# First full raw-Bass version of a two-layer GNN (softmax aggregation, then edge-gated attention, each with residual and layer norm) on one core

A Trainium2 kernel in raw Bass, reviewed for correctness before it was run.

## The reference

~~~python
import numpy as np
import jax
import jax.numpy as jnp
def _softmax(x, axis=-1):
    return jax.nn.softmax(x, axis=axis)
def _gelu(x):
    return jax.nn.gelu(x, approximate=True)
def _silu(x):
    return jax.nn.silu(x)
def _sigmoid(x):
    return jax.nn.sigmoid(x)
def _layernorm(x, axis=-1, eps=1e-05):
    m = jnp.mean(x, axis=axis, keepdims=True)
    v = jnp.var(x, axis=axis, keepdims=True)
    return (x - m) / jnp.sqrt(v + eps)
def _scatter_add(tgt, idx, src, axis=0):
    return tgt.at[idx].add(src)
def _segment_sum(src, seg, n):
    return jax.ops.segment_sum(src, seg, n)
kernel_name = 'mk_gnn_resnorm_d2_gnn_r8_7e9587'
def setup_inputs(seed: int=0):
    np.random.seed(seed)
    _w = jnp.asarray
    def _rec_inputs():
        import jax
        import jax.numpy as jnp
        _gk = jax.random.key(seed)
        x = -0.0001006 + 1 * jax.random.normal(jax.random.fold_in(_gk, 1), (12500, 96), jnp.float32)
        _s = jax.random.randint(jax.random.fold_in(_gk, 2), (100000,), 0, 12500, jnp.int32)
        _d = jax.random.randint(jax.random.fold_in(_gk, 3), (100000,), 0, 12500, jnp.int32)
        _loop = jnp.arange(12500, dtype=jnp.int32)
        src = jnp.concatenate([_s, _d, _loop])
        dst = jnp.concatenate([_d, _s, _loop])
        _o = jnp.argsort(dst, stable=True)
        src = src[_o]
        dst = dst[_o]
        edge_attr_96 = 5.93493e-05 + 1.00006 * jax.random.normal(jax.random.fold_in(_gk, 12), (212500, 96), jnp.float32)
        return (x, src, dst, edge_attr_96)
    x, src, dst, edge_attr_96 = _rec_inputs()
    def _L0_gnn_setup():
        import jax, jax.numpy as jnp
        import numpy as np
        EPS = 1e-07
        BETA = 1.0
        key = jax.random.key(seed)
        k1, k2, k3, k4 = jax.random.split(key, 4)
        N, E, D_IN, D_OUT = (6250, 100000, 96, 96)
        feat = jax.random.normal(k1, (N, D_IN), dtype=jnp.float32)
        src = jax.random.randint(k2, (E,), 0, N, dtype=jnp.int32)
        dst = jax.random.randint(k3, (E,), 0, N, dtype=jnp.int32)
        W = jax.random.normal(k4, (D_IN, D_OUT), dtype=jnp.float32) / np.sqrt(D_IN)
        b = jnp.zeros((D_OUT,), dtype=jnp.float32)
        return {'feat': feat, 'src': src, 'dst': dst, 'W': W, 'b': b}
    _L0_gnn_all = _L0_gnn_setup()
    _L0_gnn_in = {k: v for k, v in _L0_gnn_all.items() if k in ('W', 'b')}
    del _L0_gnn_all
    def _L1_gnn_setup():
        import jax, jax.numpy as jnp
        import numpy as np
        N_NODES = 6250
        N_EDGES = 100000
        IN_DIM = 96
        NUM_HEADS = 8
        HEAD_DIM = IN_DIM // NUM_HEADS
        key = jax.random.key(seed)
        ks = jax.random.split(key, 11)
        s = 1.0 / np.sqrt(IN_DIM)
        return {'x': jax.random.normal(ks[0], (N_NODES, IN_DIM), dtype=jnp.float32), 'edge_index': jax.random.randint(ks[1], (2, N_EDGES), 0, N_NODES, dtype=jnp.int64), 'edge_attr': jax.random.normal(ks[2], (N_EDGES, IN_DIM), dtype=jnp.float32), 'Wq': jax.random.normal(ks[3], (IN_DIM, IN_DIM), dtype=jnp.float32) * s, 'bq': jax.random.normal(ks[4], (IN_DIM,), dtype=jnp.float32) * s, 'Wk': jax.random.normal(ks[5], (IN_DIM, IN_DIM), dtype=jnp.float32) * s, 'bk': jax.random.normal(ks[6], (IN_DIM,), dtype=jnp.float32) * s, 'We': jax.random.normal(ks[7], (IN_DIM, IN_DIM), dtype=jnp.float32) * s, 'be': jax.random.normal(ks[8], (IN_DIM,), dtype=jnp.float32) * s, 'Wv': jax.random.normal(ks[9], (IN_DIM, IN_DIM), dtype=jnp.float32) * s, 'bv': jax.random.normal(ks[10], (IN_DIM,), dtype=jnp.float32) * s}
    _L1_gnn_all = _L1_gnn_setup()
    _L1_gnn_in = {k: v for k, v in _L1_gnn_all.items() if k in ('Wq', 'bq', 'Wk', 'bk', 'We', 'be', 'Wv', 'bv')}
    del _L1_gnn_all
    return {'x': x, 'src': src, 'dst': dst, 'edge_attr_96': edge_attr_96, 'L0_gnn_W': _L0_gnn_in['W'], 'L0_gnn_b': _L0_gnn_in['b'], 'L1_gnn_Wq': _L1_gnn_in['Wq'], 'L1_gnn_bq': _L1_gnn_in['bq'], 'L1_gnn_Wk': _L1_gnn_in['Wk'], 'L1_gnn_bk': _L1_gnn_in['bk'], 'L1_gnn_We': _L1_gnn_in['We'], 'L1_gnn_be': _L1_gnn_in['be'], 'L1_gnn_Wv': _L1_gnn_in['Wv'], 'L1_gnn_bv': _L1_gnn_in['bv']}
def reference(x, src, dst, edge_attr_96, L0_gnn_W, L0_gnn_b, L1_gnn_Wq, L1_gnn_bq, L1_gnn_Wk, L1_gnn_bk, L1_gnn_We, L1_gnn_be, L1_gnn_Wv, L1_gnn_bv):
    import jax
    import jax.numpy as jnp
    def _L0_gnn_ref(feat, src, dst, W, b):
        import jax, jax.numpy as jnp
        import numpy as np
        EPS = 1e-07
        BETA = 1.0
        N = feat.shape[0]
        m = jax.nn.relu(feat[src]) + EPS
        logits = BETA * m
        seg_max = jax.ops.segment_max(logits, dst, num_segments=N)
        ex = jnp.exp(logits - seg_max[dst])
        denom = jax.ops.segment_sum(ex, dst, num_segments=N)
        a = ex / denom[dst]
        msg = jax.ops.segment_sum(a * m, dst, num_segments=N)
        feats = feat + msg
        return feats @ W + b
    def _L1_gnn_ref(x, edge_index, edge_attr, Wq, bq, Wk, bk, We, be, Wv, bv):
        import jax, jax.numpy as jnp
        import numpy as np
        N_NODES = 6250
        N_EDGES = 100000
        IN_DIM = 96
        NUM_HEADS = 8
        HEAD_DIM = IN_DIM // NUM_HEADS
        N = x.shape[0]
        H, D = (NUM_HEADS, HEAD_DIM)
        Q_h = (x @ Wq + bq).reshape(N, H, D)
        K_h = (x @ Wk + bk).reshape(N, H, D)
        V_h = (x @ Wv + bv).reshape(N, H, D)
        E = (edge_attr @ We + be).reshape(-1, H, D)
        src_idx = edge_index[0]
        dst_idx = edge_index[1]
        src = K_h[src_idx]
        dest = Q_h[dst_idx]
        score = src * dest / jnp.sqrt(jnp.asarray(D, x.dtype))
        score = score * E
        score = jnp.exp(jnp.clip(score.sum(-1, keepdims=True), -5.0, 5.0))
        msg = V_h[src_idx] * score
        wV = jax.ops.segment_sum(msg, dst_idx, num_segments=N)
        Z = jax.ops.segment_sum(score, dst_idx, num_segments=N)
        h_out = wV / (Z + 1e-06)
        return h_out.reshape(N, H * D)
    edge_index = jnp.stack([src, dst])
    x = _layernorm(x + _L0_gnn_ref(x, src, dst, L0_gnn_W, L0_gnn_b), axis=-1)
    x = _layernorm(x + _L1_gnn_ref(x, edge_index, edge_attr_96, L1_gnn_Wq, L1_gnn_bq, L1_gnn_Wk, L1_gnn_bk, L1_gnn_We, L1_gnn_be, L1_gnn_Wv, L1_gnn_bv), axis=-1)
    return x
_drawn_inputs = setup_inputs
def setup_inputs(seed=0):
    import zlib
    import numpy as np
    out = dict(_drawn_inputs(seed))
    spreads = {'L0_gnn_b': (0.0, 0.1)}
    factors = {}
    for name, (base, spread) in spreads.items():
        noise = np.random.default_rng([zlib.crc32(name.encode()), seed]).standard_normal(out[name].shape)
        drawn = base * np.exp(spread * noise) if base else spread * noise
        out[name] = jnp.asarray(drawn.astype(out[name].dtype))
    for name, factor in factors.items():
        out[name] = (out[name] * factor).astype(out[name].dtype)
    return out
~~~

## The kernel

A first version; none has passed the check yet.

The kernel walks the dst-sorted edges as (edge tile, node tile) steps. A step table built on the chip from each edge tile's last destination gives the pairs. Each step gathers source rows by indirect DMA, builds a one-hot of relative destinations, and scatters with a matmul into SBUF-resident sums addressed by a register. The first layer replaces the segment max by a global max, so one node table of exp and exp·m is enough. The second layer takes Q by a transposed one-hot matmul and the edge projection by its own matmul, software-pipelined one group ahead over PE, ACT, DVE, Pool and SP.

~~~python
from contextlib import ExitStack
import concourse.bass as bass
from concourse import mybir
from concourse.alu_op_type import AluOpType as ALU
FP32 = mybir.dt.float32
I32 = mybir.dt.int32
U16 = mybir.dt.uint16
BF16 = mybir.dt.bfloat16
ACT = mybir.ActivationFunctionType
AX = mybir.AxisListType
DVE_ENGINE = mybir.EngineType.DVE
PE_ENGINE = mybir.EngineType.PE
SP_ENGINE = mybir.EngineType.SP
P = 128
NODES, EDGES, D, HEADS = 12500, 212500, 96, 8
HD = D // HEADS
NT = -(-NODES // P)
ET = -(-EDGES // P)
LAST_ROWS = NODES - (NT - 1) * P
G = 4
RING = 4
BODY = G * RING
TURNS = -(-(ET + NT - 1) // BODY)
SCOLS = -(-((TURNS + 1) * BODY) // P)
STEPS = SCOLS * P
W0 = 2 * D
W1 = D + HEADS
PAIRS = NT // 2
BLOCKS = 7
BT = NT // BLOCKS
EPS_MSG, EPS_LN, EPS_Z, CLIP = 1e-7, 1e-5, 1e-6, 5.0
def build(nc, x, ids, dst_last, edge_t, w0, wqkv, we, out):
    ctx = ExitStack()
    with ctx:
        def sb(name, shape, dt=FP32):
            return ctx.enter_context(nc.sbuf_tensor(name, shape, dt))
        def ps(name, shape, dt=FP32):
            return ctx.enter_context(nc.psum_tensor(name, shape, dt))
        def sem(name):
            return ctx.enter_context(nc.semaphore(name))
        table0 = nc.dram_tensor("table0", (NT * P, W0), FP32, kind="Internal").ap()
        table1 = nc.dram_tensor("table1", (NT * P, 2 * D), FP32, kind="Internal").ap()
        steps_dram = nc.dram_tensor("steps_dram", (4, STEPS), I32, kind="Internal").ap()
        xs = sb("xs", [P, NT, D])
        sums = sb("sums", [P, NT * W0])
        qs = sb("qs", [P, NT * D])
        rows = sb("rows", [P, RING, G, W0])
        onehot = sb("onehot", [P, RING, G, P])
        score = sb("score", [P, G, HEADS])
        idx = sb("idx", [P, RING, G], I32)
        src_t = sb("src_t", [P, STEPS], U16)
        rel_t = sb("rel_t", [P, STEPS], BF16)
        step_tab = sb("step_tab", [4, STEPS], I32)
        iota_n = sb("iota_n", [P, P])
        ident = sb("ident", [P, P])
        w0_sb = sb("w0_sb", [D + 1, D])
        wqkv_sb = sb("wqkv_sb", [D + 1, 3 * D])
        we_sb = sb("we_sb", [D + 1, D])
        xt = sb("xt", [D + 1, 2, P])
        stage = sb("stage", [P, 2, D])
        stat = sb("stat", [P, 2, NT])
        gmax = sb("gmax", [P, 2])
        used = [0]
        def carve(home, shape, dt=FP32, parts=P):
            n = 1
            for c in shape:
                n *= c
            t = home[0:parts, used[0]:used[0] + n]
            used[0] += n
            if dt != FP32:
                t = t.bitcast(dt)
            if len(shape) == 2:
                t = t.rearrange("p (a b) -> p a b", b=shape[1])
            if len(shape) == 3:
                t = t.rearrange("p (a b c) -> p a b c", b=shape[1], c=shape[2])
            return t
        ids_g = carve(qs, [SCOLS, 2 * P], I32)
        rel_s = carve(qs, [SCOLS, P])
        src_s = carve(qs, [SCOLS, P])
        hit = carve(qs, [ET])
        small = carve(qs, [5, SCOLS])
        pack = carve(qs, [4, SCOLS])
        pack_i = carve(qs, [P], I32, 4 * SCOLS)
        step_i = carve(qs, [SCOLS], I32)
        iota_p = carve(qs, [P], I32)
        iota_s = carve(qs, [SCOLS], I32)
        assert used[0] <= NT * D
        last_i = rows[:, :, :, :].rearrange("p a b c -> p (a b c)")[:, 0:ET].bitcast(I32)
        end_step = onehot[:, :, :, :].rearrange("p a b c -> p (a b c)")[:, 0:ET]
        used[0] = NT * W1
        ea = carve(sums, [RING, G, P], parts=D + 1)
        onehot_t = carve(sums, [2, G, P])
        vals = carve(sums, [2, G, W1])
        prod = carve(sums, [G, D])
        iota_e = carve(sums, [ET], I32)
        assert used[0] <= NT * W0
        sums0 = sums[:, :].rearrange("p (k c) -> p k c", c=W0)
        sums1 = sums[:, 0:NT * W1].rearrange("p (k c) -> p k c", c=W1)
        kv_ring = rows[:, :, 0:2, :]
        sq = sums0[:, :, 0:D]
        sq1 = qs[:, :].rearrange("p (k c) -> p k c", c=D)
        feat = sq1
        ps_a = ps("ps_a", [P, 2, 2, 256])
        ps_a2 = ps("ps_a2", [P, 2, 2, 256])
        ps_sum0 = [ps_a, ps_a2]
        ps_t = ps("ps_t", [P, G, P])
        ps_x = [ps("ps_x0", [P, G, P]), ps("ps_x1", [P, G, P])]
        ps_misc = ps("ps_misc", [P, 4 * P])
        ps_e = [ps_a[:, 0].rearrange("p a b -> p (a b)")[:, 0:G * D], ps_a[:, 1].rearrange("p a b -> p (a b)")[:, 0:G * D]]
        ps_q = [ps_a2[:, 0].rearrange("p a b -> p (a b)")[:, 0:G * D], ps_a2[:, 1].rearrange("p a b -> p (a b)")[:, 0:G * D]]
        ps_sum1 = [ps_x[b][:, :, 0:W1] for b in range(2)]
        s_in = sem("s_in")
        s_x = sem("s_x")
        s_iota = sem("s_iota")
        s_dve = sem("s_dve")
        s_step = sem("s_step")
        s_ids = sem("s_ids")
        s_tin = sem("s_tin")
        s_tps = sem("s_tps")
        s_tcp = sem("s_tcp")
        s_pack = sem("s_pack")
        s_tab = sem("s_tab")
        s_gm = sem("s_gm")
        s_gall = sem("s_gall")
        s_gneg = sem("s_gneg")
        s_exp0 = sem("s_exp0")
        s_t0 = sem("s_t0")
        s_t0w = sem("s_t0w")
        s_slot = sem("s_slot")
        s_rows = [sem(f"s_rows{r}") for r in range(RING)]
        s_hot = sem("s_hot")
        s_sum = sem("s_sum")
        s_feat = sem("s_feat")
        s_xps = sem("s_xps")
        s_xt = sem("s_xt")
        s_h = sem("s_h")
        s_res = sem("s_res")
        s_cent = sem("s_cent")
        s_sq = sem("s_sq")
        s_var = sem("s_var")
        s_std = sem("s_std")
        s_x1 = sem("s_x1")
        s_fst = sem("s_fst")
        s_yst = sem("s_yst")
        s_yps = sem("s_yps")
        s_yt = sem("s_yt")
        s_qkv = sem("s_qkv")
        s_qcp = sem("s_qcp")
        s_kvcp = sem("s_kvcp")
        s_kvw = [sem(f"s_kvw{r}") for r in range(2)]
        s_slot1 = sem("s_slot1")
        s_rows1 = [sem(f"s_rows1_{r}") for r in range(RING)]
        s_ea = [sem(f"s_ea{r}") for r in range(RING)]
        s_hot1 = sem("s_hot1")
        s_tr = sem("s_tr")
        s_ones = sem("s_ones")
        s_trc = sem("s_trc")
        s_eu = sem("s_eu")
        s_qe = sem("s_qe")
        s_add = sem("s_add")
        s_add1 = sem("s_add1")
        s_mid = sem("s_mid")
        s_clip = sem("s_clip")
        s_exp1 = sem("s_exp1")
        s_vals = sem("s_vals")
        s_sum1 = sem("s_sum1")
        s_cent1 = sem("s_cent1")
        s_sq1 = sem("s_sq1")
        s_var1 = sem("s_var1")
        s_std1 = sem("s_std1")
        s_y = sem("s_y")
        s_out = sem("s_out")
        nodes = "(k p) c -> p k c"
        why = "the step table is clamped to the tiles when it is made"
        def step_values(engine, row, at, top):
            return nc.values_load_multi_w_load_instructions(
                step_tab[row:row + 1, bass.ds(at, G)], engines=[engine], min_val=0, max_val=top,
                skip_runtime_bounds_check_because=why)[1]
        block = ctx.enter_context(nc.Block())
        @block.sync
        def _(sp):
            sp.dma_start(last_i, dst_last.to_broadcast([P, ET])).then_inc(s_in, 16)
            sp.dma_start(xs[:, :, :], x.rearrange(nodes, p=P)).then_inc(s_x, 16)
            sp.dma_start(w0_sb[:, :], w0).then_inc(s_in, 16)
            sp.dma_start(wqkv_sb[:, :], wqkv).then_inc(s_in, 16)
            sp.dma_start(we_sb[:, :], we).then_inc(s_in, 16)
            sp.wait_ge(s_pack, 1)
            sp.dma_start(steps_dram.rearrange("q (j s) -> (q j) s", s=P), pack_i).then_inc(s_tab, 16)
            sp.wait_ge(s_tab, 16)
            sp.dma_start(step_tab[:, :], steps_dram).then_inc(s_tab, 16)
            for b in range(BLOCKS):
                sp.wait_ge(s_t0, b + 1)
                sp.dma_start(table0[b * BT * P:(b + 1) * BT * P].rearrange(nodes, p=P),
                             sums0[:, b * BT:(b + 1) * BT]).then_inc(s_t0w, 16)
            sp.wait_ge(s_kvcp, 1)
            sp.dma_start(table1[0:2 * P].rearrange(nodes, p=P), kv_ring[:, 0]).then_inc(s_kvw[0], 16)
            with sp.Fori(0, (PAIRS - 1) // 2) as i:
                for b in range(2):
                    sp.wait_ge(s_kvcp, i * 2 + (2 + b))
                    sp.dma_start(table1[bass.ds(i * (4 * P) + (2 + 2 * b) * P, 2 * P)].rearrange(nodes, p=P),
                                 kv_ring[:, (1 + b) % 2]).then_inc(s_kvw[(1 + b) % 2], 16)
            def load_edges(at, r):
                for u, tile in enumerate(step_values(SP_ENGINE, 3, at, ET - 1)):
                    sp.dma_start(ea[0:D, r, u, :],
                                 edge_t[bass.ds(tile, 1)].rearrange("a c e -> (a c) e")).then_inc(s_ea[r], 16)
            sp.wait_ge(s_var, 1)
            for r in range(RING):
                load_edges(r * G, r)
            with sp.Fori(0, TURNS) as i:
                for r in range(RING):
                    sp.wait_ge(s_eu, i * RING + (r + 1))
                    load_edges(i * BODY + (BODY + r * G), r)
            for b in range(BLOCKS):
                sp.wait_ge(s_y, b + 1)
                full = BT if b < BLOCKS - 1 else BT - 1
                sp.dma_start(out[b * BT * P:(b * BT + full) * P].rearrange(nodes, p=P),
                             xs[:, b * BT:b * BT + full]).then_inc(s_out, 16)
            sp.dma_start(out[(NT - 1) * P:NODES], xs[0:LAST_ROWS, NT - 1]).then_inc(s_out, 16)
            sp.wait_ge(s_out, 16 * (BLOCKS + 1))
            for r in range(RING):
                sp.wait_ge(s_ea[r], 16 * G * (TURNS + 1))
        @block.gpsimd
        def _(pool):
            pool.iota(iota_e, pattern=[[1, ET]], base=0, channel_multiplier=0).then_inc(s_iota, 1)
            pool.iota(iota_p, pattern=[[1, P]], base=0, channel_multiplier=0).then_inc(s_iota, 1)
            pool.iota(iota_s, pattern=[[P, SCOLS]], base=0, channel_multiplier=1).then_inc(s_iota, 1)
            pool.wait_ge(s_iota, 3)
            pool.memset(xt[D:D + 1, :, :], 1.0).then_inc(s_iota, 1)
            pool.wait_ge(s_iota, 4)
            pool.memset(ident[:, :], 1.0).then_inc(s_iota, 1)
            pool.wait_ge(s_iota, 5)
            pool.affine_select(out=ident[:, :], in_=ident[:, :], compare_op=ALU.is_equal, fill=0.0,
                               base=0, pattern=[[-1, P]], channel_multiplier=1).then_inc(s_iota, 1)
            pool.wait_ge(s_step, 1)
            for j in range(SCOLS):
                pool.indirect_dma_start(out=ids_g[:, j, :], out_offset=None, in_=ids,
                                        in_offset=bass.IndirectOffsetOnAxis(ap=step_i[:, j:j + 1], axis=0)
                                        ).then_inc(s_ids, 16)
            pool.wait_ge(s_gm, 1)
            pool.partition_all_reduce(gmax[:, 1:2], gmax[:, 0:1], P, bass.bass_isa.ReduceOp.max).then_inc(s_gall, 1)
            pool.wait_ge(s_t0w, 16 * BLOCKS)
            with pool.Fori(0, TURNS) as i:
                for r in range(RING):
                    pool.wait_ge(s_slot, i * RING + (r + 1))
                    pool.nop(nofuse=True)
                    for u in range(G):
                        pool.indirect_dma_start(out=rows[:, r, u, :], out_offset=None, in_=table0,
                                                in_offset=bass.IndirectOffsetOnAxis(ap=idx[:, r, u:u + 1], axis=0)
                                                ).then_inc(s_rows[r], 16)
            def stage_features(t, s_ready, s_staged, s_used):
                pool.wait_ge(s_ready, 1)
                pool.tensor_copy(stage[:, :, :], t[:, 0:2, :]).then_inc(s_staged, 1)
                with pool.Fori(1, PAIRS) as i:
                    pool.wait_ge(s_used, i)
                    pool.nop(nofuse=True)
                    pool.tensor_copy(stage[:, :, :], t[:, bass.ds(i * 2, 2), :]).then_inc(s_staged, 1)
            stage_features(feat, s_feat, s_fst, s_xps)
            stage_features(xs, s_x1, s_yst, s_yps)
            pool.wait_ge(s_kvw[0], 16 * ((PAIRS + 1) // 2))
            pool.wait_ge(s_kvw[1], 16 * (PAIRS // 2))
            pool.wait_ge(s_sq, 1)
            pool.memset(ea[D:D + 1, :, :, :], 1.0).then_inc(s_ones, 1)
            with pool.Fori(0, TURNS) as i:
                for r in range(RING):
                    pool.wait_ge(s_slot1, i * RING + (r + 1))
                    pool.nop(nofuse=True)
                    for u in range(G):
                        pool.indirect_dma_start(out=rows[:, r, u, :], out_offset=None, in_=table1,
                                                in_offset=bass.IndirectOffsetOnAxis(ap=idx[:, r, u:u + 1], axis=0)
                                                ).then_inc(s_rows1[r], 16)
        @block.tensor
        def _(pe):
            pe.wait_ge(s_iota, 6)
            for c in range(2 * SCOLS // 4 + 1):
                if c < 2 * SCOLS // 4:
                    pe.wait_ge(s_tin, 1 + (4 * c >= SCOLS))
                    if c:
                        pe.wait_ge(s_tcp, c)
                    for u in range(4):
                        n = 4 * c + u
                        m = rel_s[:, n, :] if n < SCOLS else src_s[:, n - SCOLS, :]
                        last = nc.tensor.transpose(ps_misc[:, u * P:(u + 1) * P], m, ident[:, :])
                    last.then_inc(s_tps, 1)
                else:
                    pe.wait_ge(s_tcp, c)
                    nc.tensor.transpose(ps_misc[0:4 * SCOLS, 0:P], pack[:, :, :].rearrange("p q j -> p (q j)"),
                                        ident[:, :]).then_inc(s_tps, 1)
            with pe.Fori(0, TURNS) as i:
                for r in range(RING):
                    pe.wait_ge(s_hot, i * RING + (r + 1))
                    pe.wait_ge(s_rows[r], i * (16 * G) + 16 * G)
                    for u in range(G):
                        last = nc.tensor.matmul(ps_sum0[r % 2][:, u // 2, u % 2, 0:W0], onehot[:, r, u, :],
                                                rows[:, r, u, :], start=True, stop=True)
                    last.then_inc(s_sum, 1)
            pe.wait_ge(s_feat, 1)
            with pe.Fori(0, PAIRS) as i:
                pe.wait_ge(s_fst, i + 1)
                for u in range(2):
                    last = nc.tensor.transpose(ps_misc[0:D, u * P:(u + 1) * P], stage[:, u, :], ident[:, :])
                last.then_inc(s_xps, 1)
                pe.wait_ge(s_xt, i + 1)
                for u in range(2):
                    last = nc.tensor.matmul(ps_x[0][:, u, 0:D], xt[:, u, :], w0_sb[:, :], start=True, stop=True)
                last.then_inc(s_h, 1)
                pe.wait_ge(s_res, i + 1)
            pe.wait_ge(s_x1, 1)
            with pe.Fori(0, PAIRS) as i:
                pe.wait_ge(s_yst, i + 1)
                for u in range(2):
                    last = nc.tensor.transpose(ps_misc[0:D, u * P:(u + 1) * P], stage[:, u, :], ident[:, :])
                last.then_inc(s_yps, 1)
                pe.wait_ge(s_yt, i + 1)
                for u in range(2):
                    nc.tensor.matmul(ps_t[:, u, 0:D], xt[:, u, :], wqkv_sb[:, 0:D], start=True, stop=True)
                    last = nc.tensor.matmul(ps_x[u][:, 0:2, :].rearrange("p a b -> p (a b)")[:, 0:2 * D],
                                            xt[:, u, :], wqkv_sb[:, D:3 * D], start=True, stop=True)
                last.then_inc(s_qkv, 1)
                pe.wait_ge(s_qcp, i + 1)
                pe.wait_ge(s_kvcp, i + 1)
            def scores_ahead(at, r, n, turn):
                pe.wait_ge(s_hot1, n)
                for u in range(G):
                    last = nc.tensor.transpose(ps_t[:, u, :], onehot[:, r, u, :], ident[:, :])
                last.then_inc(s_tr, 1)
                pe.wait_ge(s_ea[r], turn)
                for u in range(G):
                    last = nc.tensor.matmul(ps_e[r % 2][:, u * D:(u + 1) * D], ea[:, r, u, :], we_sb[:, :],
                                            start=True, stop=True)
                last.then_inc(s_eu, 1)
                offs = step_values(PE_ENGINE, 2, at, (NT - 1) * D)
                pe.wait_ge(s_trc, n)
                for u in range(G):
                    last = nc.tensor.matmul(ps_q[r % 2][:, u * D:(u + 1) * D], onehot_t[:, r % 2, u, :],
                                            qs[:, bass.ds(offs[u], D)], start=True, stop=True)
                last.then_inc(s_qe, 1)
            def sum_values(r, n):
                pe.wait_ge(s_vals, n)
                for u in range(G):
                    last = nc.tensor.matmul(ps_sum1[r % 2][:, u, :], onehot[:, r, u, :], vals[:, r % 2, u, :],
                                            start=True, stop=True)
                last.then_inc(s_sum1, 1)
            pe.wait_ge(s_tab, 32)
            pe.wait_ge(s_ones, 1)
            scores_ahead(0, 0, 1, 16 * G)
            for r in range(RING):
                if r:
                    sum_values(r - 1, r)
                scores_ahead((r + 1) * G, (r + 1) % RING, r + 2, 16 * G * (1 + (r == RING - 1)))
            with pe.Fori(1, TURNS) as i:
                for r in range(RING):
                    sum_values((r - 1) % RING, i * RING + r)
                    scores_ahead(i * BODY + (r + 1) * G, (r + 1) % RING, i * RING + (r + 2),
                                 i * (16 * G) + 16 * G * (1 + (r == RING - 1)))
            sum_values(RING - 1, TURNS * RING)
        @block.scalar
        def _(act):
            act.wait_ge(s_gneg, 1)
            for b in range(BLOCKS):
                nc.scalar.activation(sums0[:, b * BT:(b + 1) * BT, 0:D], sums0[:, b * BT:(b + 1) * BT, D:W0],
                                     ACT.Exp, bias=gmax[:, 0:1]).then_inc(s_exp0, 1)
            with act.Fori(0, PAIRS) as i:
                act.wait_ge(s_xps, i + 1)
                nc.scalar.copy(xt[0:D, :, :].rearrange("p a b -> p (a b)"), ps_misc[0:D, 0:2 * P]).then_inc(s_xt, 1)
            act.wait_ge(s_cent, 1)
            nc.scalar.activation(sq, xs[:, :, :], ACT.Square).then_inc(s_sq, 1)
            act.wait_ge(s_var, 1)
            nc.scalar.activation(stat[:, 1, :], stat[:, 0, :], ACT.Sqrt).then_inc(s_std, 1)
            def keys_values(i, b):
                act.wait_ge(s_yps, i + 1)
                nc.scalar.copy(xt[0:D, :, :].rearrange("p a b -> p (a b)"), ps_misc[0:D, 0:2 * P]).then_inc(s_yt, 1)
                act.wait_ge(s_qkv, i + 1)
                for u in range(2):
                    last = nc.scalar.copy(kv_ring[:, b, u, :], ps_x[u][:, 0:2, :].rearrange("p a b -> p (a b)")[:, 0:2 * D])
                last.then_inc(s_kvcp, 1)
            keys_values(0, 0)
            keys_values(1, 1)
            def later(i, b, turn):
                act.wait_ge(s_kvw[b], turn)
                keys_values(i, b)
            with act.Fori(1, (PAIRS - 1) // 2) as i:
                for b in range(2):
                    later(i * 2 + b, b, i * 16)
            later(PAIRS - 1, 0, 16 * ((PAIRS - 1) // 2))
            def copy_onehot(b, n):
                act.wait_ge(s_tr, n)
                nc.scalar.copy(onehot_t[:, b, :, :], ps_t[:, :, :]).then_inc(s_trc, 1)
            copy_onehot(0, 1)
            with act.Fori(0, TURNS) as i:
                for r in range(RING):
                    copy_onehot((r + 1) % 2, i * RING + (r + 2))
                    act.wait_ge(s_clip, i * RING + (r + 1))
                    nc.scalar.activation(vals[:, r % 2, :, D:W1], score[:, :, :], ACT.Exp).then_inc(s_exp1, 1)
            act.wait_ge(s_cent1, 1)
            nc.scalar.activation(sq1, xs[:, :, :], ACT.Square).then_inc(s_sq1, 1)
            act.wait_ge(s_var1, 1)
            nc.scalar.activation(stat[:, 1, :], stat[:, 0, :], ACT.Sqrt).then_inc(s_std1, 1)
        @block.vector
        def _(dve):
            chain = [0]
            def link(ins):
                chain[0] += 1
                ins.then_inc(s_dve, 1)
                dve.wait_ge(s_dve, chain[0])
            V = nc.vector
            cnt, kf, pen, kc = small[:, 0, :], small[:, 1, :], small[:, 2, :], small[:, 3, :]
            stepf = small[:, 4, :]
            dve.wait_ge(s_in, 64)
            dve.wait_ge(s_iota, 6)
            link(V.tensor_scalar(last_i, last_i, 7, None, ALU.logical_shift_right))
            link(V.tensor_copy(end_step, iota_e))
            link(V.tensor_tensor(end_step, end_step, last_i, ALU.add))
            V.tensor_copy(iota_n[:, :], iota_p)
            link(V.tensor_copy(stepf, iota_s))
            for j in range(SCOLS):
                link(V.tensor_scalar(hit, end_step, stepf[:, j:j + 1], None, ALU.is_lt, ALU.add, accum_out=cnt[:, j:j + 1]))
            link(V.tensor_tensor(kf, stepf, cnt, ALU.subtract))
            link(V.tensor_scalar(pen, cnt, float(ET), 1.0e6, ALU.is_ge, ALU.mult))
            link(V.tensor_scalar(pack[:, 3, :], cnt, float(ET - 1), None, ALU.min))
            V.tensor_copy(step_i, pack[:, 3, :]).then_inc(s_step, 1)
            link(V.tensor_scalar(kc, kf, float(NT - 1), None, ALU.min))
            V.tensor_scalar(pack[:, 0, :], kc, float(W0), None, ALU.mult)
            V.tensor_scalar(pack[:, 1, :], kc, float(W1), None, ALU.mult)
            V.tensor_scalar(pack[:, 2, :], kc, float(D), None, ALU.mult)
            link(V.tensor_scalar(kf, kf, float(P), None, ALU.mult))
            link(V.tensor_tensor(kf, kf, pen, ALU.add))
            dve.wait_ge(s_x, 16)
            m = sums0[:, :, D:W0]
            link(V.tensor_scalar(m, xs[:, :, :], 0.0, EPS_MSG, ALU.max, ALU.add))
            V.tensor_reduce(gmax[:, 0:1], m, AX.XY, ALU.max).then_inc(s_gm, 1)
            dve.wait_ge(s_gall, 1)
            V.tensor_scalar(gmax[:, 0:1], gmax[:, 1:2], -1.0, None, ALU.mult).then_inc(s_gneg, 1)
            dve.wait_ge(s_ids, 16 * SCOLS)
            for j in range(SCOLS):
                last = V.tensor_scalar(rel_s[:, j, :], ids_g[:, j, P:2 * P], kf[:, j:j + 1], None, ALU.subtract)
            last.then_inc(s_tin, 1)
            V.tensor_copy(src_s, ids_g[:, :, 0:P]).then_inc(s_tin, 1)
            for c in range(2 * SCOLS // 4):
                dve.wait_ge(s_tps, c + 1)
                for half in range(2):
                    n = 4 * c + 2 * half
                    t = rel_t if n < SCOLS else src_t
                    at = (n if n < SCOLS else n - SCOLS) * P
                    last = V.tensor_copy(t[:, at:at + 2 * P], ps_misc[:, half * 2 * P:(half + 1) * 2 * P])
                last.then_inc(s_tcp, 1)
            dve.wait_ge(s_tps, 2 * SCOLS // 4 + 1)
            V.tensor_copy(pack_i, ps_misc[0:4 * SCOLS, 0:P]).then_inc(s_pack, 1)
            for b in range(BLOCKS):
                dve.wait_ge(s_exp0, b + 1)
                t = sums0[:, b * BT:(b + 1) * BT]
                V.tensor_tensor(t[:, :, D:W0], t[:, :, D:W0], t[:, :, 0:D], ALU.mult).then_inc(s_t0, 1)
            def fill_slot(at, r, s):
                V.tensor_copy(idx[:, r, :], src_t[:, bass.ds(at, G)] if not isinstance(at, int) else src_t[:, at:at + G]
                              ).then_inc(s, 1)
            def make_onehot(at, r, u, n, s):
                rel = rel_t[:, bass.ds(at, n)] if not isinstance(at, int) else rel_t[:, at:at + n]
                ins = V.tensor_tensor(onehot[:, r, u:u + n, :], iota_n[:, :].unsqueeze(1).to_broadcast([P, n, P]),
                                      rel.unsqueeze(2).to_broadcast([P, n, P]), ALU.is_equal)
                if s is not None:
                    ins.then_inc(s, 1)
            for r in range(RING):
                fill_slot(r * G, r, s_slot)
            for r in range(2):
                make_onehot(r * G, r, 0, G, s_hot)
            dve.wait_ge(s_t0w, 16 * BLOCKS)
            dve.wait_ge(s_tab, 32)
            V.memset(sums[:, :], 0.0).then_inc(s_add, 1)
            with dve.Fori(0, TURNS) as i:
                for r in range(RING):
                    offs = step_values(DVE_ENGINE, 0, i * BODY + r * G, (NT - 1) * W0)
                    dve.wait_ge(s_sum, i * RING + (r + 1))
                    fill_slot(i * BODY + (BODY + r * G), r, s_slot)
                    for u in range(G):
                        dve.wait_ge(s_add, i * BODY + (r * G + u + 1))
                        acc = sums[:, bass.ds(offs[u], W0)]
                        V.tensor_tensor(acc, acc, ps_sum0[r % 2][:, u // 2, u % 2, 0:W0], ALU.add).then_inc(s_add, 1)
                        make_onehot(i * BODY + ((r + 2) * G + u), (r + 2) % RING, u, 1, s_hot if u == G - 1 else None)
            dve.wait_ge(s_add, TURNS * BODY + 1)
            f = feat
            link(V.tensor_scalar(f, sums0[:, :, 0:D], 0.0, None, ALU.is_equal))
            link(V.tensor_tensor(f, f, sums0[:, :, 0:D], ALU.add))
            link(V.reciprocal(f, f))
            link(V.tensor_tensor(f, f, sums0[:, :, D:W0], ALU.mult))
            V.tensor_tensor(f, f, xs[:, :, :], ALU.add).then_inc(s_feat, 1)
            with dve.Fori(0, PAIRS) as i:
                dve.wait_ge(s_h, i + 1)
                xv = xs[:, bass.ds(i * 2, 2), :]
                V.tensor_tensor(xv, xv, ps_x[0][:, 0:2, 0:D], ALU.add).then_inc(s_res, 1)
            dve.wait_ge(s_res, PAIRS)
            def layer_norm(s_c, s_s, s_v, s_r, squares):
                link(V.tensor_reduce(stat[:, 0, :], xs[:, :, :], AX.X, ALU.add))
                link(V.tensor_scalar(stat[:, 0, :], stat[:, 0, :], 1.0 / D, None, ALU.mult))
                V.tensor_tensor(xs[:, :, :], xs[:, :, :], stat[:, 0, :].unsqueeze(2).to_broadcast([P, NT, D]),
                                ALU.subtract).then_inc(s_c, 1)
                dve.wait_ge(s_s, 1)
                link(V.tensor_reduce(stat[:, 0, :], squares, AX.X, ALU.add))
                V.tensor_scalar(stat[:, 0, :], stat[:, 0, :], 1.0 / D, EPS_LN, ALU.mult, ALU.add).then_inc(s_v, 1)
                dve.wait_ge(s_r, 1)
                link(V.reciprocal(stat[:, 1, :], stat[:, 1, :]))
            layer_norm(s_cent, s_sq, s_var, s_std, sq)
            V.tensor_tensor(xs[:, :, :], xs[:, :, :], stat[:, 1, :].unsqueeze(2).to_broadcast([P, NT, D]),
                            ALU.mult).then_inc(s_x1, 1)
            V.memset(sums[:, 0:NT * W1], 0.0).then_inc(s_add1, 1)
            with dve.Fori(0, PAIRS) as i:
                dve.wait_ge(s_qkv, i + 1)
                for u in range(2):
                    last = V.tensor_scalar(qs[:, bass.ds(i * (2 * D) + u * D, D)], ps_t[:, u, 0:D],
                                           float(HD) ** -0.5, None, ALU.mult)
                last.then_inc(s_qcp, 1)
            def add_sums(at, r, n, done):
                offs = step_values(DVE_ENGINE, 1, at, (NT - 1) * W1)
                def add(u):
                    if u == 0:
                        dve.wait_ge(s_sum1, n)
                    dve.wait_ge(s_add1, done + (u + 1))
                    acc = sums[:, bass.ds(offs[u], W1)]
                    V.tensor_tensor(acc, acc, ps_sum1[r % 2][:, u, :], ALU.add).then_inc(s_add1, 1)
                return add
            def group(at, r, n, turn, before, mid):
                add = before or (lambda u: None)
                dve.wait_ge(s_rows1[r], turn)
                dve.wait_ge(s_qe, n)
                V.tensor_tensor(prod[:, :, :], rows[:, r, :, 0:D], ps_q[r % 2].rearrange("p (a b) -> p a b", b=D),
                                ALU.mult).then_inc(s_mid, 1)
                add(0)
                dve.wait_ge(s_mid, mid + 1)
                V.tensor_tensor(prod[:, :, :], prod[:, :, :], ps_e[r % 2].rearrange("p (a b) -> p a b", b=D),
                                ALU.mult).then_inc(s_mid, 1)
                add(1)
                dve.wait_ge(s_mid, mid + 2)
                V.tensor_reduce(score[:, :, :], prod[:, :, :].rearrange("p a (h d) -> p (a h) d", d=HD), AX.X,
                                ALU.add).then_inc(s_mid, 1)
                add(2)
                dve.wait_ge(s_mid, mid + 3)
                V.tensor_scalar(score[:, :, :], score[:, :, :], -CLIP, CLIP, ALU.max, ALU.min).then_inc(s_clip, 1)
                add(3)
                make_onehot(at + 2 * G, (r + 2) % RING, 0, G, s_hot1)
                dve.wait_ge(s_exp1, n)
                V.tensor_tensor(vals[:, r % 2, :, 0:D].rearrange("p a (h d) -> p a h d", d=HD),
                                rows[:, r, :, D:2 * D].rearrange("p a (h d) -> p a h d", d=HD),
                                vals[:, r % 2, :, D:W1].unsqueeze(3).to_broadcast([P, G, HEADS, HD]),
                                ALU.mult).then_inc(s_vals, 1)
                fill_slot(at + BODY, r, s_slot1)
            for r in range(RING):
                fill_slot(r * G, r, s_slot1)
            for r in range(2):
                make_onehot(r * G, r, 0, G, s_hot1)
            for r in range(RING):
                group(r * G, r, r + 1, 16 * G, add_sums((r - 1) * G, r - 1, r, (r - 1) * G) if r else None, 3 * r)
            with dve.Fori(1, TURNS) as i:
                for r in range(RING):
                    group(i * BODY + r * G, r, i * RING + (r + 1), i * (16 * G) + 16 * G,
                          add_sums(i * BODY + (r - 1) * G, (r - 1) % RING, i * RING + r, i * BODY + (r - 1) * G),
                          i * (3 * RING) + 3 * r)
            add = add_sums(TURNS * BODY - G, RING - 1, TURNS * RING, TURNS * BODY - G)
            for u in range(G):
                add(u)
            dve.wait_ge(s_add1, TURNS * BODY + 1)
            z = sums1[:, :, D:W1]
            link(V.tensor_scalar(z, z, EPS_Z, None, ALU.add))
            link(V.reciprocal(z, z))
            for h in range(HEADS):
                w = sums1[:, :, h * HD:(h + 1) * HD]
                last = V.tensor_tensor(w, w, z[:, :, h:h + 1].to_broadcast([P, NT, HD]), ALU.mult)
            link(last)
            link(V.tensor_tensor(xs[:, :, :], xs[:, :, :], sums1[:, :, 0:D], ALU.add))
            layer_norm(s_cent1, s_sq1, s_var1, s_std1, sq1)
            for b in range(BLOCKS):
                t = xs[:, b * BT:(b + 1) * BT]
                V.tensor_tensor(t, t, stat[:, 1, b * BT:(b + 1) * BT].unsqueeze(2).to_broadcast([P, BT, D]),
                                ALU.mult).then_inc(s_y, 1)
def kernel(x, src, dst, edge_attr_96, L0_gnn_W, L0_gnn_b, L1_gnn_Wq, L1_gnn_bq, L1_gnn_Wk, L1_gnn_bk,
           L1_gnn_We, L1_gnn_be, L1_gnn_Wv, L1_gnn_bv):
    import numpy as np
    import concourse.bacc as bacc
    from concourse.bass_utils import run_bass_kernel_spmd
    x, src, dst, edge, w0, b0, wq, bq, wk, bk, we, be, wv, bv = (
        np.asarray(a) for a in (x, src, dst, edge_attr_96, L0_gnn_W, L0_gnn_b, L1_gnn_Wq, L1_gnn_bq, L1_gnn_Wk,
                                L1_gnn_bk, L1_gnn_We, L1_gnn_be, L1_gnn_Wv, L1_gnn_bv))
    x_pad = np.concatenate([x, np.zeros((NT * P - NODES, D), x.dtype)])
    src = np.concatenate([src, np.zeros(ET * P - EDGES, src.dtype)]).reshape(ET, P)
    dst = np.concatenate([dst, np.full(ET * P - EDGES, NT * P - 1, dst.dtype)]).reshape(ET, P)
    edge = np.concatenate([edge, np.zeros((ET * P - EDGES, D), edge.dtype)])
    arrays = {
        "in_x": x_pad,
        "in_ids": np.concatenate([src, dst], axis=1),
        "in_dst_last": dst[:, P - 1].reshape(1, ET),
        "in_edge_t": edge.reshape(ET, P, D).transpose(0, 2, 1),
        "in_w0": np.concatenate([w0, b0[None]]),
        "in_wqkv": np.concatenate([np.concatenate([wq, wk, wv], axis=1), np.concatenate([bq, bk, bv])[None]]),
        "in_we": np.concatenate([we, be[None]]),
    }
    arrays = {k: np.ascontiguousarray(v) for k, v in arrays.items()}
    nc = bacc.Bacc("TRN2", target_bir_lowering=False, num_devices=1)
    aps = [nc.dram_tensor(k, v.shape, mybir.dt.from_np(v.dtype), kind="ExternalInput").ap()
           for k, v in arrays.items()]
    out = nc.dram_tensor("out", (NODES, D), FP32, kind="ExternalOutput").ap()
    build(nc, *aps, out)
    return run_bass_kernel_spmd(nc, [arrays], core_ids=[0]).results[0]["out"]
~~~

## The check

The check is the build for the chip, then a run in the instruction-level simulator with its race detector on. The run must end, and the outputs must be finite and agree with the reference within bounds. The ways it can end:

A. it passes
B. a data race: two accesses to the same memory (SBUF, PSUM or DRAM) that nothing orders, a PSUM bank conflict among them
C. a semaphore race: a wait that different increments can meet, or an increment or clear that is not ordered with a wait and can change what the wait sees
D. deadlock or hang: instructions wait on each other for ever, whether the build finds the cycle, the simulator stops, or the run times out
E. NaN or inf turns up in an output or on the way
F. wrong values: finite, but they differ from the reference by more than the check allows
G. a read of memory that was never written or still holds another tile's data, or an access out of bounds
H. the build refuses the kernel: no space, an operand or instruction that the hardware rules do not allow, or a check of the builder such as low-precision accumulation
I. the chip stops the program with an error

## The review, before the run

**Sizes.** NT=98, ET=1661, TURNS=110, STEPS=1792, PAIRS=49.
- SBUF takes about 187 KiB per partition.
- PSUM takes exactly eight banks (2+2+1+2+1).
- The carves use 9239 of 9408 columns in `qs` and 16141 of 18816 in `sums`.

**Step table.** `end_step` = e + (last dst >> 7) is strictly increasing, and the padding dst 12543 makes its last value 1757.
- Steps 1758 and up get the 1e6 penalty, so their one-hot is zero.
- The highest table index read is 1775.
- `rel_t` in bf16 is exact for 0..127, and no other value rounds into that range.

**Setup transposes.** `pe.wait_ge(s_tin, 1 + (4 * c >= SCOLS))` looks wrong at c=3. Blocks 14 and 15 are `src_s`, yet the wait is only 1. `pe.wait_ge(s_tcp, c)` with c=3 closes it, because those DVE copies are issued after the `src_s` copy and DVE is FIFO. DVE's later reads of `rel_t` and `src_t` are ordered through `s_tps` 8, which follows `s_tcp` 7.

**Layer 0 loop.**
- PE group g waits `s_hot` ≥ g+1. That needs DVE group g−2 to have issued its last `make_onehot`, after its four PSUM adds, so `ps_sum0[g%2]` is free.
- `fill_slot` follows `s_sum`, so `idx` and `rows` are free.
- `s_rows[r]` is awaited at its full count, 64 per turn.
- The read-modify-writes on `sums` are serialised by `s_add`, which reaches 1761.

**Overlays.**
- `sq` in `sums` is read before `s_var`, and SP loads `ea` only after that.
- Pool's ones row comes after `s_x1`.
- The `sums` memset stops at column 10192, where `ea` begins.
- `qs` scratch is drained before `feat` is written: DVE has `s_tps` 8 and `s_tab` 32.
- `sq1` over `qs` is safe. The last Q matmul (group 440) precedes `sum_values(RING - 1, TURNS * RING)` on PE, and DVE waits for that result before `s_cent1`.

**K/V ring.** ACT's `act.wait_ge(s_kvw[b], turn)` covers the DMA of pair i−2. Totals are 25 and 24 DMAs, matching Pool's waits.

**Layer 1 pipeline.** PE order is sa(0), sa(1), sv(0), sa(2), sv(1), and so on to sa(440), sv(439).
- `ps_t` has one buffer, but sa(g) waits `s_trc` g+1 before sa(g+1) can write it.
- `ps_e` and `ps_q` are freed by `s_hot1`, and `ps_sum1` by `s_vals`.
- `vals` and the `onehot` slot of g−2 are freed by `s_sum1` ≥ g in `add(0)`, which precedes `s_clip`.
- `score` is freed by `s_exp1`.
- Counts at the end: `s_trc` 441, `s_hot1` 442 against 441 needed, `s_ea[0]` 7104 = 64·111.
- ACT copies g+1 before exp g. That copy needs only DVE group g−1, so there is no cycle.

**PSUM.** Every matmul starts and stops its own region. The Trainium skill's PSUM page says that a start clears written bits and not data, so packing regions in one bank is sound. No bank has two engines on it unordered.

**Same-engine DVE.** The skill's VectorE page says that FIFO order does not make a read-after-write safe. The read-after-writes here go through `link`, `s_res`, `s_mid`, `s_add`, `s_add1`, or a round trip by another engine.

**Numerics.**
- Self-loops keep real denominators positive, and empty padded nodes get 1 from the is_equal term.
- exp(m − global max) stays far from underflow for normal inputs.
- Layer-norm and clip constants match the reference.
- Nothing unwritten is read: the gathers cover all rows, and both ones rows are set.

**Least trust.** Builder acceptance deserves the least trust.
- The reduce takes `prod` as [P,32,12] into `score` as [P,4,8].
- `tensor_scalar` uses `accum_out` with scalar2 None.
- PE loads registers from `step_tab` partition 2.
- An fp32 tensor is added to an int32 one.

The `gmax` reduce with `AX.XY` into a [P,1] output would need the same leniency about output shape. After that comes the reliance on in-order completion where only `last` carries an increment.

Chances: A 60%, B 11%, C 3%, D 5%, E 2%, F 5%, G 3%, H 10%, I 1%.

Forecast: A

## The result

The version passed the check.

## Why

The run settles the outcome. The version builds, ends with the race detector on, and agrees with the reference. No run with a part left out is shown, so the reasons below are read from the code, and every slip named is not run.

**Step table.** ET=1661 and NT=98 put the last real step at 1660+97=1757, while 110 turns of 16 reach step 1759.
- Steps from 1758 on get `1.0e6` added through `pen`, so their one-hot matches nothing. Offsets come from the clamped `kc`.
- Without the penalty, step 1758 would add the last edge tile again. `kf` there is 97, and the clamped edge tile is 1660.

**Setup transposes.** At c=3 the PE reads blocks 14 and 15, which are `src_s`, while `pe.wait_ge(s_tin, 1 + (4 * c >= SCOLS))` asks only for 1.
- `pe.wait_ge(s_tcp, c)` closes the gap. Those copies follow `V.tensor_copy(src_s, ids_g[:, :, 0:P])` on the in-order DVE queue.
- All of those copies are issued after the `src_s` copy, so a looser wait such as `s_tcp` ≥ c−1 would still give the order. If the PE had waited on no `s_tcp` count before c=3, the order would be gone.

**Layer 0.** Each DVE add waits for the one before, `dve.wait_ge(s_add, i * BODY + (r * G + u + 1))`, because neighbouring steps can share a node tile.
- The last `make_onehot` of group g gives `s_hot` g+3, which PE group g+2 needs before it rewrites `ps_sum0[g%2]`.
- The 256-column pitch puts two 192-wide outputs in each bank. A pitch of 192 would make the third output cross the 512-column bank edge.

**Register loads.** SP reads `step_tab` but waits only `s_tab` ≥ 16. It is covered because `sp.wait_ge(s_var, 1)` follows DVE's `dve.wait_ge(s_tab, 32)`.

**Layer 1.** PE runs one group ahead.
- ACT copies one-hot g+1 before exp g. The transposes of g+1 need `s_hot1` g+2 and `s_vals` g, both given by DVE group g−1 or earlier, so no cycle closes.
- If the one-hot of g+1 were made after group g's `s_exp1` wait, ACT and DVE would wait on each other.
- In group g, `add(0)` waits `s_sum1` ≥ g and precedes `s_clip`. So the `vals` slot of g−2 is free before exp g writes it.

**Last overlay.** `sq1` lies over `qs`, and the extra `scores_ahead` for group 440 still reads `qs`. It precedes `sum_values(RING - 1, TURNS * RING)` on the PE, and DVE waits for that count of 440 before `s_cent1`.

**DMA counts.** The edge loads give 64 per turn on each `s_ea[r]`. A slot is reloaded only after `s_eu`, so no later load can fill an earlier count.

**Numerics.** A global max replaces the segment max. It cancels in the ratio, and self-loops keep real denominators positive. Empty padded nodes are guarded by `is_equal` and `EPS_Z`.

The evidence does not settle the margin to the bounds, or which of these waits is strictly needed.

## On a chip

The Trainium skill's page on ScalarE activation LUTs reports exp off by up to 165 ULP and sqrt by up to 58 on [1,2). A simulator pass leaves open real timing, such as the rate of the many small gathers; nothing shown measures that for this kernel.

## The review in hindsight

The forecast was right. The deciding work was the layer 1 order, "sa(0), sa(1), sv(0), sa(2), sv(1)", carried to the last counts: `s_trc` 441, and `s_hot1` 442 against 441 needed. The `s_tin` wait at c=3 looks one short, and the review closed it by a second wait instead of calling a race. It also found the last reader of `qs` before the `sq1` overlay.

Two places were thin. The review never says what orders SP's register loads from `step_tab`, though SP's own wait stops at 16; the order comes through `s_var` from DVE. The line "No bank has two engines on it unordered" is a summary, and `ps_misc` is not traced in it.

The builder doubts were the mixed int32 and fp32 add, the `AX.XY` reduce, the reduce into a [P,4,8] output, PE register loads from `step_tab` partition 2, and `accum_out` with no second scalar. All of them were accepted.

## What to carry to other kernels

When a pipeline runs one group ahead, write out the engine's real order including the extra last group, and check that any overlay made after the loop waits for that group's reads. When a wait looks one short, look for a second wait on the same path before calling a race, and check that the increment it counts is on a compute instruction that follows the needed compute write on the same in-order engine. For an engine that reads a table without waiting on its full DMA count, find the engine that did wait and the semaphore that carries the order over.
